# Layer-0 edge phase and node-phase stores: hT evacuation moved from the vector to the scalar engine, with new pipeline lags on the scalar, tensor and sync engines

A Trainium2 kernel in raw Bass, reviewed for correctness before it was run.

## The reference

~~~python
import numpy as np
import jax
import jax.numpy as jnp
def _softmax(x, axis=-1):
    return jax.nn.softmax(x, axis=axis)
def _gelu(x):
    return jax.nn.gelu(x, approximate=True)
def _silu(x):
    return jax.nn.silu(x)
def _sigmoid(x):
    return jax.nn.sigmoid(x)
def _layernorm(x, axis=-1, eps=1e-05):
    m = jnp.mean(x, axis=axis, keepdims=True)
    v = jnp.var(x, axis=axis, keepdims=True)
    return (x - m) / jnp.sqrt(v + eps)
def _scatter_add(tgt, idx, src, axis=0):
    return tgt.at[idx].add(src)
def _segment_sum(src, seg, n):
    return jax.ops.segment_sum(src, seg, n)
kernel_name = 'mk_gnn_preln_d2_gnn_r32_b4cbd6'
def setup_inputs(seed: int=0):
    np.random.seed(seed)
    _w = jnp.asarray
    def _rec_inputs():
        import jax
        import jax.numpy as jnp
        _gk = jax.random.key(seed)
        x = -0.0003713 + 1 * jax.random.normal(jax.random.fold_in(_gk, 1), (50000, 256), jnp.float32)
        src = jax.random.randint(jax.random.fold_in(_gk, 2), (50000,), 0, 50000, jnp.int32)
        dst = jax.random.randint(jax.random.fold_in(_gk, 3), (50000,), 0, 50000, jnp.int32)
        _o = jnp.argsort(dst, stable=True)
        src = src[_o]
        dst = dst[_o]
        edge_type_8 = jax.random.randint(jax.random.fold_in(_gk, 13), (50000,), 0, 8, jnp.int32)
        return (x, src, dst, edge_type_8)
    x, src, dst, edge_type_8 = _rec_inputs()
    def _L0_gnn_setup():
        import jax, jax.numpy as jnp
        import numpy as np
        N_NODES = 50000
        N_EDGES = 25000
        D_IN = 256
        D_OUT = 256
        N_REL = 8
        key = jax.random.key(seed)
        k_x, k_ei, k_et, k_w = jax.random.split(key, 4)
        x = jax.random.normal(k_x, (N_NODES, D_IN), dtype=jnp.float32)
        edge_index = jax.random.randint(k_ei, (2, N_EDGES), 0, N_NODES, dtype=jnp.int32)
        edge_type = jax.random.randint(k_et, (N_EDGES,), 0, N_REL, dtype=jnp.int32)
        limit = float(np.sqrt(6.0 / (D_IN + D_OUT)))
        weight = jax.random.uniform(k_w, (N_REL, D_IN, D_OUT), dtype=jnp.float32, minval=-limit, maxval=limit)
        bias = jnp.zeros((D_OUT,), dtype=jnp.float32)
        return {'x': x, 'edge_index': edge_index, 'edge_type': edge_type, 'weight': weight, 'bias': bias}
    _L0_gnn_all = _L0_gnn_setup()
    _L0_gnn_in = {k: v for k, v in _L0_gnn_all.items() if k in ('weight', 'bias')}
    del _L0_gnn_all
    def _L1_gnn_setup():
        import jax, jax.numpy as jnp
        import numpy as np
        N = 3125
        E = 50000
        IN_FEATS = 256
        OUT_FEATS = 256
        MAXK = 32
        def _maxk(x, k):
            _, idx = jax.lax.top_k(x, k)
            rows = jnp.arange(x.shape[0])[:, None]
            mask = jnp.zeros_like(x).at[rows, idx].set(1.0)
            return x * mask
        key = jax.random.key(seed)
        k1, k2, k3, k4, k5 = jax.random.split(key, 5)
        feat = jax.random.normal(k1, (N, IN_FEATS), dtype=jnp.float32)
        W_self = jax.random.normal(k2, (IN_FEATS, OUT_FEATS), dtype=jnp.float32) * (1.0 / np.sqrt(IN_FEATS))
        W_neigh = jax.random.normal(k3, (IN_FEATS, OUT_FEATS), dtype=jnp.float32) * (1.0 / np.sqrt(IN_FEATS))
        src = jax.random.randint(k4, (E,), 0, N, dtype=jnp.int64)
        dst = jax.random.randint(k5, (E,), 0, N, dtype=jnp.int64)
        return {'feat': feat, 'W_self': W_self, 'W_neigh': W_neigh, 'src': src, 'dst': dst}
    _L1_gnn_all = _L1_gnn_setup()
    _L1_gnn_in = {k: v for k, v in _L1_gnn_all.items() if k in ('W_self', 'W_neigh')}
    del _L1_gnn_all
    return {'x': x, 'src': src, 'dst': dst, 'edge_type_8': edge_type_8, 'L0_gnn_weight': _L0_gnn_in['weight'], 'L0_gnn_bias': _L0_gnn_in['bias'], 'L1_gnn_W_self': _L1_gnn_in['W_self'], 'L1_gnn_W_neigh': _L1_gnn_in['W_neigh']}
def reference(x, src, dst, edge_type_8, L0_gnn_weight, L0_gnn_bias, L1_gnn_W_self, L1_gnn_W_neigh):
    import jax
    import jax.numpy as jnp
    def _L0_gnn_ref(x, edge_index, edge_type, weight, bias):
        import jax, jax.numpy as jnp
        import numpy as np
        N_NODES = 50000
        N_EDGES = 25000
        D_IN = 256
        D_OUT = 256
        N_REL = 8
        num_nodes = x.shape[0]
        row, col = (edge_index[0], edge_index[1])
        xt = jnp.einsum('ni,rio->rno', x, weight)
        messages = xt[edge_type, col]
        out = jax.ops.segment_sum(messages, row, num_segments=num_nodes)
        return jax.nn.relu(out + bias)
    def _L1_gnn_ref(feat, W_self, W_neigh, src, dst):
        import jax, jax.numpy as jnp
        import numpy as np
        N = 3125
        E = 50000
        IN_FEATS = 256
        OUT_FEATS = 256
        MAXK = 32
        def _maxk(x, k):
            _, idx = jax.lax.top_k(x, k)
            rows = jnp.arange(x.shape[0])[:, None]
            mask = jnp.zeros_like(x).at[rows, idx].set(1.0)
            return x * mask
        n = feat.shape[0]
        h_self = feat @ W_self
        h_neigh = feat @ W_neigh
        h_sparse = _maxk(h_neigh, MAXK)
        msg = h_sparse[src]
        summed = jax.ops.segment_sum(msg, dst, num_segments=n)
        deg = jax.ops.segment_sum(jnp.ones((src.shape[0],), dtype=feat.dtype), dst, num_segments=n)
        neigh = summed / jnp.maximum(deg, 1.0)[:, None]
        return h_self + neigh
    edge_index = jnp.stack([src, dst])
    h = jnp.maximum(_layernorm(x, axis=-1), 0.0)
    x = x + _L0_gnn_ref(h, edge_index, edge_type_8, L0_gnn_weight, L0_gnn_bias)
    h = jnp.maximum(_layernorm(x, axis=-1), 0.0)
    x = x + _L1_gnn_ref(h, L1_gnn_W_self, L1_gnn_W_neigh, src, dst)
    return x
_drawn_inputs = setup_inputs
def setup_inputs(seed=0):
    import zlib
    import numpy as np
    out = dict(_drawn_inputs(seed))
    spreads = {'L0_gnn_bias': (0.0, 0.1)}
    factors = {}
    for name, (base, spread) in spreads.items():
        noise = np.random.default_rng([zlib.crc32(name.encode()), seed]).standard_normal(out[name].shape)
        drawn = base * np.exp(spread * noise) if base else spread * noise
        out[name] = jnp.asarray(drawn.astype(out[name].dtype))
    for name, factor in factors.items():
        out[name] = (out[name] * factor).astype(out[name].dtype)
    return out
~~~

## The kernel before

This version passed the check below.

Parts that the change does not touch are left out, as marked.

~~~python
import concourse.bass as bass
from concourse import mybir
from contextlib import ExitStack
F32 = mybir.dt.float32
F16 = mybir.dt.float16
I32 = mybir.dt.int32
ALU = mybir.AluOpType
ACT = mybir.ActivationFunctionType
P = 128
D = 256
KC = D // P
N = 50000
NE = 50000
R = 8
TOPK = 32
B = 4
BE = B * P
TILES = 392
NB = TILES // B
NBT = 106
SLOTS = NBT * B
COLS = 512
NPAD = TILES * P
SPARE = NPAD
ROWS = NPAD + BE
LOW = 2048
LOWBITS = 11
EPS = 1e-5
NEG = -3.0e38
assert TILES * P >= N and (NE + R * (BE - 1)) // BE <= NBT and NB % 2 == 0 and NBT % 2 == 0
def pipeline(eng, nb, *parts):
    deepest = max(lag for _, lag in parts)
    first, last = 2 + deepest, nb - 3 + deepest % 2
# ... lines 34 to 60 left out
def graph_layers(nc, x, src, dst, etype, w_rel, bias, w_self, w_neigh, out):
    agg = nc.dram_tensor("agg", [ROWS, D], F32).ap()
    hs = nc.dram_tensor("hs", [NPAD, D], F32).ap()
    key0_rows = nc.dram_tensor("key0_rows", [SLOTS * P], F32).ap()
    key1_rows = nc.dram_tensor("key1_rows", [NPAD], F32).ap()
    low1_rows = nc.dram_tensor("low1_rows", [NPAD], F32).ap()
    ctx = ExitStack()
    with ctx:
        def sb(name, shape, dt=F32):
            return ctx.enter_context(nc.sbuf_tensor(name, shape, dt))
        def sem(name):
            return ctx.enter_context(nc.semaphore(name))
        def pair(name):
            return [sem(f"{name}_even"), sem(f"{name}_odd")]
        bank = [ctx.enter_context(nc.psum_tensor(f"bank{i}", [P, 512], F32)) for i in range(8)]
# ... lines 76 to 87 left out
        bias2 = sb("bias2", [P, 2, D])
        w0 = sb("w0", [P, R, KC, D])
        w1 = sb("w1", [P, KC, 2 * D])
        NAMES = ("type", "src", "dst")
        raw = {n: sb(f"raw_{n}", [P, COLS // P, P], I32) for n in NAMES}
# ... lines 93 to 103 left out
        LOW_HIGH = slice(2, 4)
# ... lines 105 to 122 left out
        h = two("h", [P, B, D])
        hT = two("hT", [P, KC, BE])
        msg = two("msg", [P, B * D])
        pick = [[sb(f"pick{p}{j}", [P, (j + 1) * P]) for j in range(B)] for p in range(2)]
# ... lines 127 to 188 left out
        pick0 = sem("pick0")
        hTmm0 = sem("hTmm0")
        hT0 = sem("hT0")
        msgmm0 = sem("msgmm0")
        msg0 = sem("msg0")
        extra0 = sem("extra0")
# ... lines 195 to 229 left out
        DEG = 2
# ... lines 231 to 235 left out
        def edge0_over(eng):
            for q in range(2):
                eng.wait_ge(added0[q], 16 * B * (NBT // 2))
        def node_over(eng):
            for q in range(2):
                eng.wait_ge(y_stored[q], 16 * (NB // 2))
                eng.wait_ge(top_stored[q], 16 * (NB // 2))
        block = ctx.enter_context(nc.Block())
        @block.sync
        def _(sp):
            full = NE // P
            for name, a in zip(NAMES, (etype, src, dst)):
                sp.wait_ge(consts, 1)
                c3 = (COLS // P - 1) * P
                sp.dma_start(raw[name][:, 0:3, :],
                             a[0:c3 * P].rearrange("(c r p) -> r c p", r=P, p=P)).then_inc(raw_in, 16)
                sp.dma_start(raw[name][0:full - c3, 3, :],
                             a[c3 * P:full * P].rearrange("(r p) -> r p", p=P)).then_inc(raw_in, 16)
                sp.dma_start(raw[name][full - c3:full - c3 + 1, 3, 0:NE - full * P],
                             a[full * P:NE].rearrange("(r p) -> r p", r=1)).then_inc(raw_in, 16)
            for k in range(2):
                sp.dma_start(bias2[:, k, :], bias.unsqueeze(0).to_broadcast([P, D])).then_inc(bias_in, 16)
            sp.wait_ge(bias_in, 32)
            bias2_row = bias2[:, :, :].rearrange("p k d -> p (k d)")
            for s in range(2):
                sp.dma_start(agg_halves[s], bias2_row.unsqueeze(1).to_broadcast([P, ROWS // (4 * P), 2 * D])
                             ).then_inc(agg_set, 16)
                sp.dma_start(out[SPARE + s * BE // 2:SPARE + (s + 1) * BE // 2, :].rearrange("(p k) d -> p (k d)", k=2),
                             bias2_row).then_inc(spare_set, 16)
            for r in range(R):
                sp.dma_start(w0[:, r, :, :], w_rel[r].rearrange("(c k) d -> k c d", c=KC)).then_inc(weights_in, 16)
            sp.dma_start(w1[:, :, 0:D], w_neigh.rearrange("(c k) d -> k c d", c=KC)).then_inc(weights_in, 16)
            sp.dma_start(w1[:, :, D:2 * D], w_self.rearrange("(c k) d -> k c d", c=KC)).then_inc(weights_in, 16)
            def store_rows(dram, tile, tiles, done):
                whole = tiles // P
                v = dram[0:whole * P * P].rearrange("(c r p) -> r c p", r=P, p=P)
                sp.dma_start(v, tile[:, 0:whole, :]).then_inc(done, 16)
                sp.dma_start(dram[whole * P * P:tiles * P].rearrange("(r p) -> r p", p=P),
                             tile[0:tiles - whole * P, whole, :]).then_inc(done, 16)
            sp.wait_ge(rawf_done, 1)
            store_rows(key1_rows, rawf["dst"], TILES, key1_stored)
            store_rows(low1_rows, lowrow, TILES, key1_stored)
            sp.wait_ge(keyT_done, 1)
            store_rows(key0_rows, rawf["src"], SLOTS, key0_stored)
            sp.wait_ge(key0_stored, 32)
            def load_keys0(b, r, p):
                wait_from(sp, pick0, b - 1, b, 2)
                sp.dma_start(keyrow[p][:, :], key0_rows[bass.ds(b * BE, BE)].unsqueeze(0).to_broadcast([P, BE])
                             ).then_inc(keys0_in[p], 16)
            pipeline(sp, NBT, (load_keys0, 0))
            edge0_over(sp)
            def load_nodes(b, r, p):
                wait_from(sp, x2_done, b - 1, b, 2)
                last = isinstance(b, int) and b == NB - 1
                parts = (N - (NB - 1) * BE) // B if last else P
                rows = x[(NB - 1) * BE:N, :] if last else x[bass.ds(b * BE, BE), :]
                sp.dma_start(rows_in[p][0:parts, :, :].rearrange("p j d -> p (j d)"),
                             rows.rearrange("(p j) d -> p (j d)", j=B)).then_inc(loaded[p], 16)
                sp.dma_start(agg_in[p][:, :, :].rearrange("p j d -> p (j d)"),
                             agg[bass.ds(b * BE, BE), :].rearrange("(p j) d -> p (j d)", j=B)).then_inc(loaded[p], 16)
            def store_nodes(b, r, p):
                sp.wait_ge(y_n, b + 1)
                sp.dma_start(out[bass.ds(b * BE, BE), :].rearrange("(p j) d -> p (j d)", j=B),
                             msg[p][:, :]).then_inc(y_stored[p], 16)
                sp.wait_ge(top_n, b + 1)
                sp.dma_start(hs[bass.ds(b * BE, BE), :].rearrange("(p j) d -> p (j d)", j=B),
                             top[p][:, :, :].rearrange("p j d -> p (j d)")).then_inc(top_stored[p], 16)
            pipeline(sp, NB, (load_nodes, 0), (store_nodes, 3))
            node_over(sp)
            sp.wait_ge(key1_stored, 64)
            def load_keys1(b, r, p):
                wait_from(sp, pick1, b - 1, b, 2)
                for tile, rows in ((keyrow, key1_rows), (lowkey, low1_rows)):
                    sp.dma_start(tile[p][:, :], rows[bass.ds(b * BE, BE)].unsqueeze(0).to_broadcast([P, BE])
                                 ).then_inc(keys1_in[p], 16)
            pipeline(sp, NB, (load_keys1, 0))
            sp.wait_ge(spare_set, 32)
            for q in range(2):
                sp.wait_ge(added1[q], 16 * B * (NB // 2))
        @block.gpsimd
        def _(pool):
            last = COLS // P - 1
            nc.gpsimd.memset(raw["type"][:, last, :], R)
            nc.gpsimd.memset(raw["src"][:, last, :], 0)
            nc.gpsimd.memset(raw["dst"][:, last, :], N).then_inc(consts, 1)
            nc.gpsimd.memset(ident[:, :], 0.0)
            nc.gpsimd.memset(ones[:, :], 1.0)
            nc.gpsimd.memset(before[:, :], 1.0)
            nc.gpsimd.memset(upto[:, :], 1.0)
            nc.gpsimd.memset(eps[:, :], EPS)
            for q in range(2):
                nc.gpsimd.memset(rows_in[q][:, :, :], 0.0)
            nc.gpsimd.memset(pos[:, :], 0.0).then_inc(consts, 1)
            pool.wait_ge(consts, 2)
            nc.gpsimd.affine_select(out=ident[:, :], in_=ident[:, :], compare_op=ALU.not_equal, fill=1.0,
                                    base=0, pattern=[[-1, P]], channel_multiplier=1)
            nc.gpsimd.affine_select(out=before[:, :], in_=before[:, :], compare_op=ALU.is_ge, fill=0.0,
                                    base=-1, pattern=[[1, P]], channel_multiplier=-1)
            nc.gpsimd.affine_select(out=upto[:, BE - P:BE], in_=upto[:, BE - P:BE], compare_op=ALU.is_ge,
                                    fill=0.0, base=0, pattern=[[-1, P]], channel_multiplier=1)
            nc.gpsimd.iota(part_i[:, :], pattern=[[0, 1]], base=0, channel_multiplier=1)
            nc.gpsimd.iota(spare_i[:, :], pattern=[[P, B]], base=SPARE, channel_multiplier=1)
            nc.gpsimd.iota(iota_i[:, :], pattern=[[1, COLS]], base=0, channel_multiplier=0).then_inc(consts, 1)
            def gather0(b, r, p):
                wait_from(pool, h0, b - 1, b, 2)
                wait_alone(pool, staged0, b + 1)
                for j in range(B):
                    pool.indirect_dma_start(
                        out=rows_in[p][:, j, :], out_offset=None, in_=x[:, :],
                        in_offset=bass.IndirectOffsetOnAxis(ap=gidx[p][:, j:j + 1], axis=0),
                    ).then_inc(gathered0[p], 16)
            def add0(b, r, p):
                pool.wait_ge(msg0, b + 1)
                wait_from(pool, added0[1 - p], 16 * B * (r + p), b, 1)
                wait_alone(pool, sidx0, b + 1)
                for j in range(B):
                    pool.indirect_dma_start(
                        out=agg[:, :], out_offset=bass.IndirectOffsetOnAxis(ap=sidx[p][:, j:j + 1], axis=0),
                        in_=msg[p][:, j * D:(j + 1) * D], in_offset=None, compute_op=ALU.add,
                    ).then_inc(added0[p], 16)
            pool.wait_ge(agg_set, 32)
            pipeline(pool, NBT, (gather0, 0), (add0, 3))
            edge0_over(pool)
            def relu_agg(b, r, p):
# ... lines 360 to 366 left out
            def add_self(b, r, p):
# ... lines 368 to 370 left out
                nc.gpsimd.tensor_tensor(msg[p][:, :].rearrange("p (j d) -> p j d", j=B), x2[p][:, :, :],
                                        self_sb[p][:, :, :], ALU.add).then_inc(y_n, 1)
            pipeline(pool, NB, (relu_agg, 0), (add_self, 2), (residual, 0))
            node_over(pool)
            pool.wait_ge(spare_set, 32)
# ... lines 376 to 383 left out
            def add1(b, r, p):
# ... lines 385 to 387 left out
                for j in range(B):
# ... lines 389 to 391 left out
                    ).then_inc(added1[p], 16)
            pipeline(pool, NB, (gather1, 0), (add1, 3))
        @block.vector
        def _(dve):
# ... lines 396 to 412 left out
            for k, n in enumerate(NAMES):
                dve.wait_ge(pe_done, k + 1)
                link(v.tensor_copy(tab[n][:, :], bank[k][:, :]))
            v.tensor_copy(src_i[:, :], tab["src"][:, :])
            link(v.tensor_copy(dst_i[:, :], tab["dst"][:, :]))
# ... lines 418 to 435 left out
            dve.wait_ge(pe_done, 4)
            before_me, total = bank[3][:, 0:R], bank[4][:, 0:R]
            link(v.tensor_scalar(cnt_i[:, :], total, float(BE - 1), None, ALU.add))
            link(v.tensor_scalar(cnt_i[:, :], cnt_i[:, :], 9, None, ALU.arith_shift_right))
# ... lines 440 to 458 left out
            def one_hots(b, r, p):
# ... lines 460 to 470 left out
                last.then_inc(hot, 1)
            pipeline(dve, NB, (one_hots, 0))
            dve.wait_ge(hot_used, NB)
            m = [bank[k][:, 0:SLOTS] for k in range(3)]
            s = slice(0, SLOTS)
            link(v.tensor_copy(tmp_i[:, s], m[2]))
# ... lines 477 to 480 left out
            link(v.tensor_scalar(dst_i[:, s], tmp_i[:, s], 1023, 5, ALU.bitwise_and, ALU.arith_shift_right))
            link(v.tensor_copy(tmp_f[:, s], dst_i[:, s]))
            link(v.scalar_tensor_tensor(key0[:, s], tmp_f[:, s], float(LOW), m[0], ALU.mult, ALU.add))
            link(v.tensor_scalar(tmp_f[:, s], m[2], 0.5, float(N), ALU.is_lt, ALU.mult))
            link(v.tensor_tensor(key0[:, s], key0[:, s], tmp_f[:, s], ALU.add))
            v.tensor_copy(tmp_f[:, 0:1], key0[:, 0:1]).then_inc(dve_ready, 1)
            dve.wait_ge(pe_done, 5)
            v.tensor_copy(rawf["src"][:, :, :], bank[4][:, :].rearrange("p (c q) -> p c q", q=P)
                          ).then_inc(keyT_done, 1)
            def picks(p, done):
                for j in reversed(range(B)):
                    last = v.scalar_tensor_tensor(pick[p][j][:, :], keyrow[p][:, 0:(j + 1) * P],
                                                  keycol[p][:, j:j + 1], upto[:, (B - 1 - j) * P:BE],
                                                  ALU.is_equal, ALU.mult, accum_out=seen[p][:, j:j + 1])
                last.then_inc(done, 1)
            def targets(b, p, picked, extra_sem, done):
                dve.wait_ge(picked, b + 1)
                v.scalar_tensor_tensor(extra[p][:, :], seen[p][:, :], 1.5, spare_f[:, :], ALU.is_gt,
                                       ALU.mult).then_inc(extra_sem, 1)
                dve.wait_ge(extra_sem, b + 1)
                v.tensor_tensor(sidx[p][:, :], extra[p][:, :], keycol[p][:, :], ALU.max).then_inc(done, 1)
            def statistics(b, p, source, stats_sem, var_sem):
                for j in range(B):
                    last = v.bn_stats(stats[p][:, j, :], source[p][:, j, :])
                last.then_inc(stats_sem, 1)
                wait_alone(dve, stats_sem, b + 1)
                for j in range(B):
                    last = v.bn_aggr(mv[p][:, j, :], stats[p][:, j, :])
                last.then_inc(var_sem, 1)
            def scales(b, p, std_sem, recip_sem, done):
                dve.wait_ge(std_sem, b + 1)
                v.reciprocal(rstd[p][:, :], std[p][:, :]).then_inc(recip_sem, 1)
                dve.wait_ge(recip_sem, b + 1)
                v.scalar_tensor_tensor(shift[p][:, :], mv[p][:, :, 0], -1.0, rstd[p][:, :], ALU.mult,
                                       ALU.mult).then_inc(done, 1)
            for b in range(2):
                v.tensor_copy(gidx[b][:, :], from0[:, b * B:(b + 1) * B]).then_inc(staged0, 1)
            def edge0_front(b, r, p):
                wait_from(dve, sidx0, b - 1, b, 2)
                v.tensor_copy(lowhigh[p][:, :, :], fields[:, bass.ds(b * B, B), LOW_HIGH])
                v.tensor_copy(keycol[p][:, :], key0[:, bass.ds(b * B, B)]).then_inc(col0, 1)
                dve.wait_ge(keys0_in[p], 16 * (r + 1))
                dve.wait_ge(col0, b + 1)
                picks(p, pick0)
                wait_from(dve, degrees0, b - 1, b, 2)
                for j in range(B):
                    v.tensor_scalar(one_low[p][:, j, 0:P], iota_h[:, 0:P], lowhigh[p][:, j, 0:1], None, ALU.is_equal)
                    last = v.tensor_scalar(one_high[p][:, j, 0:TILES], iota_h[:, 0:TILES], lowhigh[p][:, j, 1:2],
                                           None, ALU.is_equal)
                last.then_inc(node_hot, 1)
                dve.wait_ge(gathered0[p], 16 * B * (r + 1))
                v.tensor_copy(gidx[p][:, :], from0[:, bass.ds(b * B + 2 * B, B)]).then_inc(staged0, 1)
                statistics(b, p, rows_in, stats0, var0)
                scales(b, p, std0, recip0, rstd0)
            def edge0_back(b, r, p):
                wait_from(dve, msgmm0, 2 * b - 2, b, 2)
                dve.wait_ge(hTmm0, b + 1)
                for c in range(KC):
                    last = v.tensor_copy(hT[p][:, c, :], bank[c][:, :])
                last.then_inc(hT0, 1)
                wait_from(dve, added0[p], 16 * B * r, b, 2)
                targets(b, p, pick0, extra0, sidx0)
            pipeline(dve, NBT, (edge0_front, 0), (edge0_back, 1))
            edge0_over(dve)
            dve.wait_ge(degrees0, NBT)
            t_ = slice(0, TILES)
            link(v.tensor_copy(tmp_i[:, t_], bank[DEG][:, t_]))
            link(v.tensor_scalar(dst_i[:, t_], tmp_i[:, t_], LOW - 1, None, ALU.bitwise_and))
            link(v.tensor_copy(deg_lo[:, :], dst_i[:, t_]))
            link(v.tensor_tensor(deg_hi[:, :], tmp_i[:, t_], deg_lo[:, :], ALU.subtract))
            steps = Steps(topk_own, 2 * (TOPK // 8) * 2)
            def node_front(b, r, p):
                dve.wait_ge(std_n, b + 1)
                v.reciprocal(rstd[p][:, :], std[p][:, :]).then_inc(recip_n, 1)
                dve.wait_ge(recip_n, b + 1)
                v.tensor_tensor(shift[p][:, :], minus_mean[p][:, :], rstd[p][:, :], ALU.mult).then_inc(rstd_n, 1)
            def node_top(b, r, p):
                halves = [range(0, B // 2), range(B // 2, B)]
                ready = [None, None]
                steps.start(b)
                for k in range(TOPK // 8):
                    for half in range(2):
                        if k == 0:
                            wait_alone(dve, neigh_n, b + 1)
                        else:
                            wait_alone(dve, topk_own, ready[half])
                        for j in halves[half]:
                            last = v.max(best[:, j, :], (work if k else neigh[p])[:, j, :])
                        ready[half] = steps.mark(last)
                    for half in range(2):
                        wait_alone(dve, topk_own, ready[half])
                        for j in halves[half]:
                            last = v.match_replace(work[:, j, :], best[:, j, :],
                                                   (work if k else neigh[p])[:, j, :], NEG)
                        ready[half] = steps.mark(last)
                wait_from(dve, top_stored[p], 16 * r, b, 2)
                for half in range(2):
                    dve.wait_ge(topk_own, ready[half])
                    for j in halves[half]:
                        last = v.scalar_tensor_tensor(top[p][:, j, :], work[:, j, :], NEG, neigh[p][:, j, :],
                                                      ALU.is_equal, ALU.mult)
                last.then_inc(top_n, 1)
            pipeline(dve, NB, (node_front, 0), (node_top, 2))
            node_over(dve)
            for b in range(2):
                v.tensor_copy(gidx[b][:, :], src_i[:, b * B:(b + 1) * B]).then_inc(staged1, 1)
            degs = Steps(deg_own, 2)
            def edge1_front(b, r, p):
                wait_from(dve, sidx1, b - 1, b, 2)
                v.tensor_copy(highcol[p][:, :], node_high[:, bass.ds(b * B, B)])
                v.tensor_copy(keycol[p][:, :], tab["dst"][:, bass.ds(b * B, B)]).then_inc(col1, 1)
                dve.wait_ge(keys1_in[p], 32 * (r + 1))
                wait_from(dve, foldmm, 2 * b - 2, b, 2)
                v.tensor_scalar(lowT[p][:, :], lowkey[p][:, :], part_f[:, 0:1], None, ALU.is_equal)
                dve.wait_ge(col1, b + 1)
                picks(p, pick1)
            def edge1_back(b, r, p):
                dve.wait_ge(gathered1[p], 16 * B * (r + 1))
                v.tensor_copy(gidx[p][:, :], src_i[:, bass.ds(b * B + 2 * B, B)]).then_inc(staged1, 1)
                dve.wait_ge(degmm, b + 1)
                degs.start(b)
                for j in range(B):
                    last = v.scalar_tensor_tensor(junk[:, j, :], iota_f[:, 0:TILES], highcol[p][:, j:j + 1],
                                                  bank[j][:, 0:TILES], ALU.is_equal, ALU.mult,
                                                  accum_out=deg[p][:, j:j + 1])
                dve.wait_ge(deg_own, degs.mark(last))
                dve.wait_ge(deg_own, degs.mark(v.tensor_scalar_max(deg[p][:, :], deg[p][:, :], 1.0)))
                wait_from(dve, msg1, b - 1, b, 2)
                v.reciprocal(rstd[p][:, :], deg[p][:, :]).then_inc(rdeg1, 1)
                wait_from(dve, added1[p], 16 * B * r, b, 2)
                targets(b, p, pick1, extra1, sidx1)
            pipeline(dve, NB, (edge1_front, 0), (edge1_back, 1))
        @block.scalar
        def _(act):
            def normalise(b, p, source, var_sem, std_sem, rstd_sem, done):
                act.wait_ge(var_sem, b + 1)
                nc.scalar.activation(std[p][:, :], mv[p][:, :, 1], ACT.Sqrt, bias=eps[:, 0:1]).then_inc(std_sem, 1)
                act.wait_ge(rstd_sem, b + 1)
                for j in range(B):
                    last = nc.scalar.activation(h[p][:, j, :], source[p][:, j, :], ACT.Relu,
                                                bias=shift[p][:, j:j + 1], scale=rstd[p][:, j:j + 1])
                last.then_inc(done, 1)
            def value_rows(b, r, p):
                wait_from(act, hot_used, b - 1, b, 2)
                for j in range(B):
                    act.wait_ge(row_hot, b * B + j + 1)
                    for k in range(1, 3):
                        last = nc.scalar.activation(one_row[p][:, j, k * P:(k + 1) * P], one_low[p][:, j, 0:P],
                                                    ACT.Copy, scale=fields4[p][:, j, VALUES + k:VALUES + k + 1])
                last.then_inc(values_hot, 1)
            pipeline(act, NB, (value_rows, 0))
            def edge0_front(b, r, p):
                normalise(b, p, rows_in, var0, std0, rstd0, h0)
            def edge0_back(b, r, p):
                wait_from(act, added0[p], 16 * B * r, b, 2)
                for half in range(2):
                    act.wait_ge(msgmm0, 2 * b + half + 1)
                    last = nc.scalar.copy(msg[p][:, half * 512:(half + 1) * 512], bank[4 + 2 * p + half][:, :])
                last.then_inc(msg0, 1)
            pipeline(act, NBT, (edge0_front, 0), (edge0_back, 2))
            edge0_over(act)
            def node_stats(b, r, p):
                act.wait_ge(x2_done, b + 1)
                for j in range(B):
                    last = nc.scalar.activation(act_junk[:, j, :], x2[p][:, j, :], ACT.Copy,
                                                accum_out=total_n[p][:, j:j + 1])
                last.then_inc(sum_n, 1)
                act.wait_ge(sum_n, b + 1)
                nc.scalar.mul(minus_mean[p][:, :], total_n[p][:, :], -1.0 / D).then_inc(mean_n, 1)
                act.wait_ge(mean_n, b + 1)
                for j in range(B):
                    last = nc.scalar.activation(act_junk[:, j, :], x2[p][:, j, :], ACT.Square,
                                                bias=minus_mean[p][:, j:j + 1],
                                                accum_out=squares[p][:, j:j + 1])
                last.then_inc(var_n, 1)
                act.wait_ge(var_n, b + 1)
                nc.scalar.activation(std[p][:, :], squares[p][:, :], ACT.Sqrt, bias=eps[:, 0:1],
                                     scale=1.0 / D).then_inc(std_n, 1)
            def node_front(b, r, p):
                act.wait_ge(rstd_n, b + 1)
                for j in range(B):
                    last = nc.scalar.activation(h[p][:, j, :], x2[p][:, j, :], ACT.Relu,
                                                bias=shift[p][:, j:j + 1], scale=rstd[p][:, j:j + 1])
                last.then_inc(h_n, 1)
            def node_back(b, r, p):
                wait_from(act, top_n, b - 1, b, 2)
                wait_from(act, y_n, b - 1, b, 2)
                for j in range(B):
                    act.wait_ge(mm_n, b * B + j + 1)
                    last = nc.scalar.copy(self_sb[p][:, j, :], bank[4 + j][:, D:2 * D])
                last.then_inc(self_n, 1)
                for j in range(B):
                    last = nc.scalar.copy(neigh[p][:, j, :], bank[4 + j][:, 0:D])
                last.then_inc(neigh_n, 1)
            def node_turned(b, r, p):
                act.wait_ge(hTtr, b + 1)
                for c in range(KC):
                    last = nc.scalar.copy(hT[p][:, c, :], bank[KC * p + c][:, :])
                last.then_inc(hT_n, 1)
            pipeline(act, NB, (node_front, 1), (node_back, 2), (node_turned, 1), (node_stats, 0))
            node_over(act)
            def edge1_back(b, r, p):
                wait_from(act, added1[p], 16 * B * r, b, 2)
                act.wait_ge(rdeg1, b + 1)
                for j in range(B):
                    if j % 2 == 0:
                        act.wait_ge(foldmm, 2 * b + j // 2 + 1)
                    last = nc.scalar.activation(msg[p][:, j * D:(j + 1) * D],
                                                bank[4 + 2 * p + j // 2][:, (j % 2) * D:(j % 2 + 1) * D],
                                                ACT.Copy, scale=rstd[p][:, j:j + 1])
                last.then_inc(msg1, 1)
            pipeline(act, NB, (edge1_back, 0))
        @block.tensor
        def _(pe):
            mm = nc.tensor.matmul
            pe.wait_ge(consts, 3)
            pe.wait_ge(rawf_done, 1)
            for k, n in enumerate(NAMES):
                for c in range(COLS // P):
                    last = nc.tensor.transpose(bank[k][:, c * P:(c + 1) * P], rawf[n][:, c, :], ident[:, :])
                last.then_inc(pe_done, 1)
            pe.wait_ge(dve_ready, 1)
            mm(bank[3][:, 0:R], before[:, :], tot[:, :], start=True, stop=True)
            mm(bank[4][:, 0:R], ones[:, 0:P], tot[:, :], start=True, stop=True).then_inc(pe_done, 1)
            def collect(b, r, p):
                pe.wait_ge(hot, b + 1)
                pe.wait_ge(values_hot, b + 1)
                for j in range(B):
                    first = isinstance(b, int) and b == 0 and j == 0
                    final = isinstance(b, int) and b == NB - 1 and j == B - 1
                    for k in range(3):
                        last = mm(bank[k][:, 0:SLOTS], one_row[p][:, j, k * P:(k + 1) * P], one_tile[p][:, j, 0:SLOTS],
                           start=first, stop=final)
                last.then_inc(hot_used, 1)
            pipeline(pe, NB, (collect, 0))
            pe.wait_ge(dve_ready, 2)
            for c in range(COLS // P):
                last = nc.tensor.transpose(bank[4][:, c * P:(c + 1) * P], key0[:, c * P:(c + 1) * P], ident[:, :])
            last.then_inc(pe_done, 1)
            pe.wait_ge(weights_in, 16 * (R + 2))
            pe.wait_ge(btype_done, 1)
            pe.wait_ge(keyT_done, 1)
            def edge0_fold(b, r, p):
                pe.wait_ge(h0, b + 1)
                pe.wait_ge(pick0, b + 1)
                wait_from(pe, hT0, b, b, 1)
                for c in range(KC):
                    for j in reversed(range(B)):
                        last = mm(bank[c][:, 0:(j + 1) * P], h[p][:, j, c * P:(c + 1) * P],
                                  pick[p][j][:, :], start=(j == B - 1), stop=(j == 0))
                last.then_inc(hTmm0, 1)
                pe.wait_ge(node_hot, b + 1)
                for j in range(B):
                    last = mm(bank[DEG][:, 0:TILES], one_low[p][:, j, 0:P], one_high[p][:, j, 0:TILES],
                              start=isinstance(b, int) and b == 0 and j == 0,
                              stop=isinstance(b, int) and b == NBT - 1 and j == B - 1)
                last.then_inc(degrees0, 1)
            def edge0_product(b, r, p):
                rel = nc.tensor.value_load(btype[0:1, bass.ds(b, 1)], min_val=0, max_val=R - 1)
                wait_from(pe, msg0, b - 1, b, 2)
                pe.wait_ge(hT0, b + 1)
                for j in range(B):
                    for c in range(KC):
                        last = mm(bank[4 + 2 * p + j // 2][:, (j % 2) * D:(j % 2 + 1) * D],
                                  hT[p][:, c, j * P:(j + 1) * P],
                                  w0[:, bass.ds(rel, 1), c, :].rearrange("k r d -> k (r d)"),
                                  start=(c == 0), stop=(c == KC - 1))
                    if j % 2:
                        last.then_inc(msgmm0, 1)
            pipeline(pe, NBT, (edge0_fold, 0), (edge0_product, 1))
            edge0_over(pe)
            def node_turn(b, r, p):
                pe.wait_ge(h_n, b + 1)
                for c in range(KC):
                    for j in range(B):
                        last = nc.tensor.transpose(bank[KC * p + c][:, j * P:(j + 1) * P],
                                                   h[p][:, j, c * P:(c + 1) * P], ident[:, :])
                last.then_inc(hTtr, 1)
            def node_product(b, r, p):
                pe.wait_ge(hT_n, b + 1)
                wait_from(pe, neigh_n, b, b, 1)
                for j in range(B):
                    for c in range(KC):
                        last = mm(bank[4 + j][:, :], hT[p][:, c, j * P:(j + 1) * P], w1[:, c, :],
                                  start=(c == 0), stop=(c == KC - 1))
                    last.then_inc(mm_n, 1)
            pipeline(pe, NB, (node_turn, 0), (node_product, 0))
            node_over(pe)
            def edge1_degree(b, r, p):
                pe.wait_ge(pick1, b + 1)
                wait_from(pe, rdeg1, b, b, 1)
                for j in range(B):
                    mm(bank[j][:, 0:TILES], lowT[p][:, j * P:(j + 1) * P], deg_lo[:, :], start=True, stop=False)
                    last = mm(bank[j][:, 0:TILES], lowT[p][:, j * P:(j + 1) * P], deg_hi[:, :], start=False,
                              stop=True)
                last.then_inc(degmm, 1)
            def edge1_fold(b, r, p):
                pe.wait_ge(gathered1[p], 16 * B * (r + 1))
                wait_from(pe, msg1, b - 1, b, 2)
                for i in range(B):
                    for j in range(i, B):
                        last = mm(bank[4 + 2 * p + i // 2][:, (i % 2) * D:(i % 2 + 1) * D],
                                  pick[p][j][:, i * P:(i + 1) * P], rows_in[p][:, j, :],
                                  start=(j == i), stop=(j == B - 1))
                    if i % 2:
                        last.then_inc(foldmm, 1)
            pipeline(pe, NB, (edge1_fold, 1), (edge1_degree, 0))
_INS = ["x", "src", "dst", "edge_type_8", "L0_gnn_weight", "L0_gnn_bias", "L1_gnn_W_self", "L1_gnn_W_neigh"]
def kernel(**inputs):
    import numpy as _np
    import concourse.bacc as _bacc
    from concourse import mybir as _mybir
    from concourse.bass_utils import run_bass_kernel_spmd as _run
    nc = _bacc.Bacc("TRN2", target_bir_lowering=False, num_devices=1)
    arrays, args = {}, []
    for name in _INS:
        a = _np.ascontiguousarray(inputs[name])
        arrays[f"in_{name}"] = a
        args.append(nc.dram_tensor(f"in_{name}", a.shape, _mybir.dt.from_np(a.dtype), kind="ExternalInput").ap())
    args.append(nc.dram_tensor("out_rows", (ROWS, D), F32, kind="ExternalOutput").ap())
    graph_layers(nc, *args)
    r = _run(nc, [arrays], core_ids=[0])
    return r.results[0]["out_rows"][:N]
~~~

## The change

The vector engine is relieved of copying the folded, transposed activations from PSUM into `hT`. The scalar engine does that at the head of each trip in `edge0_turned`. The tensor engine now runs a block's relation product directly after its fold, and the scalar engine evacuates messages one trip earlier. In the node phase the sync engine stores `y` at lag 3 and the sparse top-k rows at lag 4.

~~~diff
--- before.py
+++ after.py
@@ -292,16 +292,17 @@
                 sp.dma_start(rows_in[p][0:parts, :, :].rearrange("p j d -> p (j d)"),
                              rows.rearrange("(p j) d -> p (j d)", j=B)).then_inc(loaded[p], 16)
                 sp.dma_start(agg_in[p][:, :, :].rearrange("p j d -> p (j d)"),
                              agg[bass.ds(b * BE, BE), :].rearrange("(p j) d -> p (j d)", j=B)).then_inc(loaded[p], 16)
-            def store_nodes(b, r, p):
+            def store_y(b, r, p):
                 sp.wait_ge(y_n, b + 1)
                 sp.dma_start(out[bass.ds(b * BE, BE), :].rearrange("(p j) d -> p (j d)", j=B),
                              msg[p][:, :]).then_inc(y_stored[p], 16)
+            def store_top(b, r, p):
                 sp.wait_ge(top_n, b + 1)
                 sp.dma_start(hs[bass.ds(b * BE, BE), :].rearrange("(p j) d -> p (j d)", j=B),
                              top[p][:, :, :].rearrange("p j d -> p (j d)")).then_inc(top_stored[p], 16)
-            pipeline(sp, NB, (load_nodes, 0), (store_nodes, 3))
+            pipeline(sp, NB, (load_nodes, 0), (store_y, 3), (store_top, 4))
             node_over(sp)
             sp.wait_ge(key1_stored, 64)
             def load_keys1(b, r, p):
                 wait_from(sp, pick1, b - 1, b, 2)
@@ -532,13 +533,8 @@
                 v.tensor_copy(gidx[p][:, :], from0[:, bass.ds(b * B + 2 * B, B)]).then_inc(staged0, 1)
                 statistics(b, p, rows_in, stats0, var0)
                 scales(b, p, std0, recip0, rstd0)
             def edge0_back(b, r, p):
-                wait_from(dve, msgmm0, 2 * b - 2, b, 2)
-                dve.wait_ge(hTmm0, b + 1)
-                for c in range(KC):
-                    last = v.tensor_copy(hT[p][:, c, :], bank[c][:, :])
-                last.then_inc(hT0, 1)
                 wait_from(dve, added0[p], 16 * B * r, b, 2)
                 targets(b, p, pick0, extra0, sidx0)
             pipeline(dve, NBT, (edge0_front, 0), (edge0_back, 1))
             edge0_over(dve)
@@ -630,15 +626,21 @@
                 last.then_inc(values_hot, 1)
             pipeline(act, NB, (value_rows, 0))
             def edge0_front(b, r, p):
                 normalise(b, p, rows_in, var0, std0, rstd0, h0)
+            def edge0_turned(b, r, p):
+                wait_from(act, msgmm0, 2 * b - 2, b, 2)
+                act.wait_ge(hTmm0, b + 1)
+                for c in range(KC):
+                    last = nc.scalar.copy(hT[p][:, c, :], bank[c][:, :])
+                last.then_inc(hT0, 1)
             def edge0_back(b, r, p):
                 wait_from(act, added0[p], 16 * B * r, b, 2)
                 for half in range(2):
                     act.wait_ge(msgmm0, 2 * b + half + 1)
                     last = nc.scalar.copy(msg[p][:, half * 512:(half + 1) * 512], bank[4 + 2 * p + half][:, :])
                 last.then_inc(msg0, 1)
-            pipeline(act, NBT, (edge0_front, 0), (edge0_back, 2))
+            pipeline(act, NBT, (edge0_turned, 1), (edge0_front, 0), (edge0_back, 1))
             edge0_over(act)
             def node_stats(b, r, p):
                 act.wait_ge(x2_done, b + 1)
                 for j in range(B):
@@ -746,9 +748,9 @@
                                   w0[:, bass.ds(rel, 1), c, :].rearrange("k r d -> k (r d)"),
                                   start=(c == 0), stop=(c == KC - 1))
                     if j % 2:
                         last.then_inc(msgmm0, 1)
-            pipeline(pe, NBT, (edge0_fold, 0), (edge0_product, 1))
+            pipeline(pe, NBT, (edge0_fold, 0), (edge0_product, 0))
             edge0_over(pe)
             def node_turn(b, r, p):
                 pe.wait_ge(h_n, b + 1)
                 for c in range(KC):
~~~

## The check

The check is the build for the chip, then a run in the instruction-level simulator with its race detector on. The run must end, and the outputs must be finite and agree with the reference within bounds. The ways it can end:

A. it passes
B. a data race: two accesses to the same memory (SBUF, PSUM or DRAM) that nothing orders, a PSUM bank conflict among them
C. a semaphore race: a wait that different increments can meet, or an increment or clear that is not ordered with a wait and can change what the wait sees
D. deadlock or hang: instructions wait on each other for ever, whether the build finds the cycle, the simulator stops, or the run times out
E. NaN or inf turns up in an output or on the way
F. wrong values: finite, but they differ from the reference by more than the check allows
G. a read of memory that was never written or still holds another tile's data, or an access out of bounds
H. the build refuses the kernel: no space, an operand or instruction that the hardware rules do not allow, or a check of the builder such as low-precision accumulation
I. the chip stops the program with an error

## The review, before the run

**Waits lost by the vector engine.** This is the place that deserves the least trust. Old `edge0_back` on DVE waited for `hTmm0 >= b + 1`, which also protected `pick[p]`. `picks(p, pick0)` in `edge0_front(b)` overwrites tiles that `edge0_fold(b-2)` reads. The `degrees0` wait comes only after `picks`, and `sidx0`, `keys0_in` and `col0` say nothing about that fold.

A longer chain replaces the wait:
- On ACT at step b-1, `edge0_turned(b-2)` comes first and waits for `hTmm0 >= b-1`.
- Then `normalise(b-1)` issues the Sqrt that raises `std0` to b.
- DVE waits for `std0 >= b` in `scales(b-1)`, before `edge0_front(b)`.

For b=2: fold(0), `hTmm0`=1, turned(0), std(1), `std0`=2, picks(2). The chain holds because `(edge0_turned, 1)` is listed before `(edge0_front, 0)`.

**`h[p]`.** ACT rewrites it in `edge0_front(b)`, and fold(b-2) read it. The old protection was product(b-3) following fold(b-2) on PE, and the lag change removes that. Now turned(b-1) precedes front(b) and waits for `hTmm0 >= b`, so fold(b-1) is already done. Safe.

**`hT[p]`.** ACT writes it and PE reads it after `pe.wait_ge(hT0, b + 1)`. The rewrite waits for `msgmm0 >= 2b-2`, meaning products 0 to b-2 are done. Safe.

**Banks 0 and 1.** fold(b) waits for `hT0 >= b`, so turned(b-1) has finished reading. DVE no longer touches these banks in this phase. Bank 2 (`DEG`) is written only by PE until `degrees0 >= NBT`.

**Banks 4 to 7.** product(b) waits for `msg0 >= b-1`, and back(b-2) was the last reader of that pair. ACT reads each half after `2b+half+1`. No two engines touch one of these banks at once.

**`msg[p]`, `sidx[p]`.** The waits on `added0[p] >= 16*B*r` remain on ACT and DVE, and r earlier adds of that parity make exactly that count.

**Other DVE buffers.** `one_low` and `one_high` keep `degrees0`. `gidx` keeps `gathered0`. `rstd` and `shift` are covered because `gathered0` follows `h0 >= b-1`. `keycol` and `lowhigh` are covered by `sidx0 >= b-1`.

**Deadlock, edge phase.**
- PE product(t) needs turned(t), which is first in ACT step t+1 and needs only fold(t) and product(t-2).
- ACT front(t+1) needs gather0(t+1), which needs `h0 >= t` and `staged0 >= t+2`, the latter supplied by DVE front(t-1).
- ACT back(t) needs product(t) and add0(t-2). That add follows gather0(t+1) on the pool queue and needs `msg0 >= t-1`, from ACT step t-1.
- DVE back(t-1) needs add0(t-3), which needs back(t-3) from ACT step t-2.

Every dependency points backwards. At the end, ACT runs one more step for turned(105) and back(105).

**Node phase.** SP step t runs load(t), y(t-3), top(t-4). node_top(b) waits for store_top(b-2) at SP step b+2. Before it stand load(b+2), needing residual(b), and store_y(b-1), needing add_self(b-1). Neither needs node_top(b). `top[p]` is protected by `wait_from(dve, top_stored[p], 16 * r, b, 2)`. The `y_stored` wait of `add_self` lies in lines not shown and is unchanged. `node_over` counts remain 49 stores per parity.

**Pipeline helper.** Deepest 4 gives first 6 and last 95 inclusive, which is 90 steps and even. PE deepest 0 gives 2 to 103, which is 102 steps. Blocks 0, NBT-1 and NB-1 stay static, so the `isinstance(b, int)` tests for start, stop and the short last load still fire. The loop body itself is not shown; lag 4 is new but follows the same formula.

**Phase change.** `edge0_over` implies all of `msg0`, and back(105) follows turned(105) on ACT, so node_turn may reuse banks 0 and 1.

**Legality and numerics.** The new copy has the operand form of `node_turned`: fp32 [128, 512] from one bank to SBUF. The Trainium skill's PSUM page allows ScalarE to read PSUM. Values are unchanged.

Chances: A 88%, B 5%, C 1%, D 3%, E 0.5%, F 1%, G 0.5%, H 1%, I 0%.
Forecast: A

## The result

The version passed the check.

## Which parts matter

Each of these was run through the same check:

- the change without its part at lines 536 to 540 (from `wait_from(dve, msgmm0, 2 * b - 2, b, 2)`) of the kernel before: failed with a data race ("RaceCondition: Single-core race (core 0) / WRITE(hT0) without proper synchronization with prior op READ(hT0) which is PE instruction #1207, but this WRITE is only synchronized with PE instructions through #1202. / Prior Instruction I-3397 :  PE Matmult out=[dt.float32@bank4_set:[[512, 128], [1, 256]]] in=[dt.float32@w0_set:R[PE_tmp_3395][[4096, 128], [1, 256]], dt.float32@hT0_set:[[1024, 128], [1, 128]]] start_tensor_calc=True stop_tensor_calc=False tile_size=(128, 128) tile_position=(0, 0) ")

## Why

The version passed, so the orderings below held in that run. One run with a part left out decides the first point. The others rest on reading the lines.

**One writer of `hT`.** In the layer-0 edge phase, only ACT's `edge0_turned` now writes `hT[p]` and raises `hT0`, once per block. PE's `pe.wait_ge(hT0, b + 1)` therefore means that both copies of block b have landed. The run that kept the old DVE copy failed with "WRITE(hT0) without proper synchronization with prior op READ(hT0) which is PE instruction #1207". In that text `hT0` is the even tile: the operand is `hT0_set`.

The numbers can be counted, taking PE matmuls and transposes from 1, in the order they execute:
- 12 transposes, 2 count matmuls, 98 × 4 × 3 = 1176 `collect` matmuls and 4 transposes give 1194.
- `edge0_fold(0)` has 8 matmuls, so its last, which raises `hTmm0`, is #1202.
- Four degree matmuls reach #1206, and #1207 is the first matmul of `edge0_product(0)`. The printed operands agree: bank 4, first 256 columns, `start_tensor_calc=True stop_tensor_calc=False`.

With two copiers, the first raises `hT0` to 1 and PE starts the product. The second then writes `hT[0]`, knowing of PE only that `hTmm0` reached 1. The message does not name that writer. From then on the doubled count would also let `pe.wait_ge(hT0, b + 1)` pass early.

**`pick[p]`.** DVE lost its own wait on `hTmm0`. In `edge0_front(b)`, `picks` overwrites what fold(b-2) read. ACT step b-1 begins with `edge0_turned(b-2)`, which waits `act.wait_ge(hTmm0, b + 1)` with its own block number, so for b-1. Only then does it raise `std0` to b, and DVE's `dve.wait_ge(std_sem, b + 1)` in `scales` of block b-1 comes before `picks` of block b. If `(edge0_front, 0)` were listed before `(edge0_turned, 1)`, `std0` would reach b with only fold(b-3) known finished, and `picks` would race fold(b-2) (not run).

**`h[p]`.** Before front(b) rewrites it, turned(b-1) has waited for fold(b-1), which follows fold(b-2) on PE.

**Order on ACT.** `(edge0_turned, 1)` stands before `(edge0_back, 1)`. Were they swapped, `back(t)` would come first and wait for `msgmm0` from product(t). PE would stand at product(t) waiting for `hT0` from turned(t), later in ACT's order: a deadlock (not run).

**Banks 0 and 1.** `wait_from(pe, hT0, b, b, 1)` holds fold(b) until turned(b-1) has read them.

**Banks 4 to 7.** `wait_from(pe, msg0, b - 1, b, 2)` holds product(b) until ACT has emptied the same pair of block b-2.

**Node stores.** `node_top(b)` waits for `top_stored[p]` of block b-2, which SP issues at step b+2. Ahead of it stand load(b+2) and y(b-1), and neither needs `node_top(b)`. `top[p]` and the totals in `node_over` keep their old waits.

**Not settled.** The split stores, the PE lag and the ACT lag were not undone one at a time. The loop body of `pipeline` is left out above, and no timing is shown.

## On a chip

No run on a chip is shown. The Trainium skill's page "PSUM — Partial Sum Buffer" says that two engines touching one bank and quadrant at once raise an error there; by the code, the new ACT reads of banks 0 and 1 are kept apart from PE by `hTmm0` and `hT0`, whose increments sit on the matmul and the copy themselves. Whether ACT has time for the extra copies, and what that does to speed, is shown by nothing above.

## The review in hindsight

The forecast was right. The deciding step was to ask what else the deleted `dve.wait_ge(hTmm0, b + 1)` had protected. The review named `pick[p]` and rebuilt its ordering through `edge0_turned`, `std0` and `scales`, with the numbers for b=2. It also said that the chain depends on `(edge0_turned, 1)` being listed before `(edge0_front, 0)`.

On `hT[p]` it was brief: "ACT writes it and PE reads it". It did not state that a single engine must now raise `hT0`. The run with the DVE copy left in shows how much rests on that, but the deletion in the change already met it, so the conclusion was not affected.

The deadlock part gives the dependencies in order but does not say that swapping `edge0_turned` and `edge0_back` on ACT would close a cycle. It is a small omission in a correct argument.

## What to carry to other kernels

When work moves from one engine to another, remove the old copy together with its semaphore increment: two producers on one count let the reader start after the first, and the second can then write under it.
List every buffer that a deleted wait protected, not only the one it was written for, and find a new chain for each with block numbers.
Where that chain runs through another engine's program order, the order of the parts in its pipeline becomes part of the synchronisation.
